# A change to a kernel

A Trainium2 kernel in raw Bass. Each change is traced through the code before it is run; then its result is given, and at the end why.

## The inputs

From the reference program:

~~~python
kernel_name = 'mk_decoder_preln_d1_seqx_r8_d90bc3'
~~~

The reference program's inputs, by name, type and shape:

~~~text
x: float32 [64, 64, 128]
ctx_1024: float32 [64, 64, 128]
L0_attn_W_DQ: float32 [128, 32]
L0_attn_b_DQ: float32 [32]
L0_attn_W_UQ: float32 [32, 1024]
L0_attn_b_UQ: float32 [1024]
L0_attn_W_DKV: float32 [128, 32]
L0_attn_b_DKV: float32 [32]
L0_attn_W_UK: float32 [32, 1024]
L0_attn_b_UK: float32 [1024]
L0_attn_W_UV: float32 [32, 1024]
L0_attn_b_UV: float32 [1024]
L0_attn_W_QR: float32 [32, 256]
L0_attn_b_QR: float32 [256]
L0_attn_W_KR: float32 [128, 32]
L0_attn_b_KR: float32 [32]
L0_attn_W_O: float32 [1024, 128]
L0_attn_b_O: float32 [128]
L0_xattn_Wg: float32 [128, 8]
L0_xattn_bg: float32 [8]
L0_xattn_W1: float32 [8, 128, 512]
L0_xattn_b1: float32 [8, 512]
L0_xattn_W2: float32 [8, 512, 128]
L0_xattn_b2: float32 [8, 128]
L0_ffn_gate_w: float32 [32, 128]
L0_ffn_gate_bias: float32 [32]
L0_ffn_w_gate: float32 [32, 64, 128]
L0_ffn_w_up: float32 [32, 64, 128]
L0_ffn_w_down: float32 [32, 128, 64]
L0_ffn_sh_gate: float32 [128, 128]
L0_ffn_sh_up: float32 [128, 128]
L0_ffn_sh_down: float32 [128, 128]
~~~

## The kernel

This version passes the check below. Parts that the changes do not touch are left out, as marked.

~~~python
import math
from contextlib import ExitStack
import concourse.bass as bass
from concourse import mybir
F32 = mybir.dt.float32
F32R = mybir.dt.float32r
U32 = mybir.dt.uint32
I32 = mybir.dt.int32
ALU = mybir.AluOpType
ACT = mybir.ActivationFunctionType
AX = mybir.AxisListType
ds = bass.ds
P = 128
T, D = 4096, 128
NT = T // P
ST = 512
NS = T // ST
TPS = ST // P
S = 64
SPT = P // S
H, DK, DC, DR = 8, 128, 32, 32
QR = DC + 1
KV = DC + DR
HP = H // 2
KR = S + QR
# ... lines 26 to 31 left out
NP2 = E2 // 2
NC2 = NP2 + 1
GR, GE, TOPG = 8, 4, 4
NG = NC2 // 4 * 3 + 1
NP = 6
FB2 = (0, 1, 4, 5)
# ... lines 38 to 52 stand in the diff
SM_SCALE = 1.0 / math.sqrt(DK + DR)
HUGE = 1e30
LAG1, NB1, RB1, WB, XB, BB = 4, 6, 4, 3, 3, 6
LAG2, RB2, CB2, TB2 = 3, 4, 10, 6
BEHIND, EARLY = 5, 5
SC = 4
# ... lines 59 to 64 left out
def steps_at(i, p):
    steps = [(name, 1) for name, s in FIRST.items() if divmod(s, NC2) == (i, p)]
    return steps + [(name, j) for name, s in SLOTS.items() if name not in ("accS", "tp", "x2")
                    for j in [i + 1 if s >= 0 else i + 2] if s % NC2 == p and 2 <= j < NS]
def weighted_at():
    steps, done = {}, 0
    for n in range(NS * NC2):
        left = NS * NC2 - 1 - n
        last = max(1, done, n + 1 - min(BEHIND, left))
        steps[n], done = range(done, last), last
    assert done == NS * NC2
# ... lines 76 to 87 left out
def decoder_kernel(nc, x, ctx_in, W_DQ, b_DQ, W_UQ, b_UQ, W_DKV, b_DKV, W_UK, b_UK, W_UV, b_UV, W_QR, b_QR,
                   W_KR, b_KR, W_O, b_O, Wg, bg, W1, b1, W2, b2, gate_w, gate_bias, w_gate, w_up, w_down,
# ... lines 90 to 97 left out
    xs = nc.dram_tensor("x_sorted", (NBK * ST, D), F32, kind="Internal").ap()
    ys = nc.dram_tensor("y_sorted", (NBK * ST, D), F32, kind="Internal").ap()
    cs = nc.dram_tensor("c_rows", (NS, E2, ST), F32, kind="Internal").ap()
    xs_v, ys_v = (z.rearrange("(b p t) d -> b p t d", p=P, t=TPS) for z in (xs, ys))
    with ExitStack() as stack:
# ... lines 103 to 105 left out
        bank = [stack.enter_context(nc.psum_tensor(f"bank{i}", [P, 512], F32)) for i in range(4)]
# ... lines 107 to 110 left out
        x_all = sb("x_all", [P, NT, D])
# ... lines 112 to 115 left out
        before = sb("before", [P, GR, GR])
# ... lines 117 to 128 left out
        with ExitStack() as outer:
# ... lines 130 to 132 left out
            Nov = sb("Nov", [P, 2, D])
            obz, obb = (sb(n, [P, D]) for n in ("obz", "obb"))
# ... lines 135 to 137 left out
            bkv = sb("bkv", [2 * KV, 1])
# ... lines 139 to 157 left out
            ctxb = a("ctxb", [P, NS, TPS, P])
            cxT = a("cxT", [P, 2, 2, ST])
            lgT = a("lgT", [P, NQ, 2 * P])
            wq_a, wk_a, wv_a = (a(n, [QR, H, DK]) for n in ("wq_a", "wk_a", "wv_a"))
            wqr_a = a("wqr_a", [QR, H, DR])
            wo_a = a("wo_a", [P, H, D])
            hq = a("hq", [P, H, S])
            hk = a("hk", [P, H, DC])
            hkb = a("hkb", [P, H, 1])
            hv = a("hv", [P, H, DC])
            hvb = a("hvb", [P, H, DC])
            wdq_f, wkv_f = a("wdq_f", [P, KR]), a("wkv_f", [P, 2 * KV])
            b1f = a("b1f", [NC1, P])
            gwf = a("gwf", [E2, D])
            bo_row = a("bo_row", [1, D])
# ... lines 173 to 176 left out
            b2r = a("b2r", [E1, D])
            xn = a("xn", [P, 2, TPS, D])
            xnh, xnl = (a(n, [P, ST], F32R) for n in ("xnh", "xnl"))
            cq = a("cq", [KR, 2, ST])
            kvS = a("kvS", [2 * KV, 2, ST], F32R)
            ckvD = a("ckvD", [DC, 2, TPS * SPT, 2, S])
            kst = a("kst", [KR, 2, HP, ST])
            smax, ssum, rden = (a(n, [P, NP, H, 1]) for n in ("smax", "ssum", "rden"))
            sm = a("sm", [P, NP, H * S])
            ph = a("ph", [P, H * S])
# ... lines 187 to 189 left out
            xsb = a("xsb", [P, SC, D])
        late = stack.enter_context(ExitStack())
        bcb = allocator(late)("bcb", [P, NP2, ST])
        with ExitStack() as st:
            a = allocator(st)
            W1h, W1l, W2h, W2l = (a(n, [P, 2, F1], F32R) for n in ("W1h", "W1l", "W2h", "W2l"))
            xg = a("xg", [P, XB, TPS, D])
            xh, xl = (a(n, [P, 2, ST], F32R) for n in ("xh", "xl"))
# ... lines 198 to 200 left out
            ysb = a("ysb", [P, 2, TPS, D])
        with ExitStack() as st:
# ... lines 203 to 206 left out
            yg = a("yg", [P, 2, TPS, 2, D])
# ... lines 208 to 217 left out
            xnp = a("xnp", [P, TPS, D])
# ... lines 219 to 233 left out
        s_rope, s_bias, s_wo = (sem(n) for n in ("rope_in", "head_biases_in", "wo_in"))
        s_xin = [sem(f"x_in{i}") for i in range(3)]
# ... lines 236 to 250 left out
        s_shift, s_exp1 = sem("router1_shifted"), sem("router1_exp")
        s_picked, s_rank, s_pos, s_eb = (
            sem(n) for n in ("router1_picked", "router1_ranks", "router1_positions", "block_experts"))
        s_rows, s_rowsS = sem("rows_spread"), sem("rows_read")
        s_hps, s_hqk, s_hv = (sem(n) for n in ("heads_transposed", "hq_and_hk", "hv"))
        s_gps, s_G, s_ops, s_N = (sem(n) for n in ("absorbed", "absorbed_read", "out_products", "out_products_read"))
# ... lines 257 to 263 stand in the diff
        F = {n: sem("f2_" + n) for n in (
            "up gate act rc t dn accS tp x2 cmb1 cmb bst pstat prstd pnb pxn pxT_ps fxh xT fxl lg lgS back sc cw c_ps cT "
            "chain").split()}
        s_cs = sem("c_rows_out")
        s_bc = [sem(f"c_broadcast{g}") for g in range(4)]
        s_out = sem("out_done")
# ... lines 270 to 286 left out
        def _(sp):
            def load_x(part):
                t = (slice(0, 8), slice(8, 16), slice(16, NT))[part]
                sp.dma_start(x_all[:, t, :], x_v[:, t, :]).then_inc(s_xin[part], 16)
            def load_ctx(i):
                sp.dma_start(ctxb[:, i, :, :], ctx_v[:, i * TPS:(i + 1) * TPS, :]).then_inc(s_ctx[i // 2], 16)
            for dst, w in ((wq_a, W_UQ), (wk_a, W_UK), (wv_a, W_UV)):
                sp.dma_start(dst[0:DC, :, :], w.rearrange("c (h k) -> c h k", h=H)).then_inc(s_heads, 16)
            load_x(0)
            sp.dma_start(wqr_a[0:DC, :, :], W_QR.rearrange("c (h r) -> c h r", h=H)).then_inc(s_rope, 16)
            sp.dma_start(wqr_a[DC:QR, :, :], b_QR.rearrange("(o h r) -> o h r", o=1, h=H)).then_inc(s_rope, 16)
# ... lines 298 to 311 stand in the diff
                         wraw[:, WB - 1, 0, :].unsqueeze(1).to_broadcast([P, NBK, F1])).then_inc(s_zero, 16)
            sp.wait_ge(s_eb, 1)
            def load_raw(g):
                if g == NG - 1:
                    for n, sh in enumerate((sh_gate, sh_up, sh_down)):
                        sp.dma_start(f2_raw(g)[:, n, :], sh).then_inc(s_late, 16)
# ... lines 318 to 323 left out
                sp.dma_start(dst, src).then_inc(s_late, 16)
            def load_expert(b):
                if b == WB - 1:
                    sp.wait_ge(s_zero, 16)
                if b >= WB:
                    sp.wait_ge(B["w1l"], b - WB + 1)
                    sp.wait_ge(B["w2l"], b - WB + 1)
                if b >= BB:
                    sp.wait_ge(B["yT"], b - BB + 1)
                e = sp.value_load(ebi[0:1, b:b + 1], min_val=0, max_val=E1 - 1)
                sp.dma_start(wraw[:, b % WB, 0, :].unsqueeze(1),
                             W1[ds(e, 1), :, :].rearrange("e d f -> d e f")).then_inc(s_w[b % WB], 16)
                sp.dma_start(wraw[:, b % WB, 1, :].rearrange("p (c d) -> p c d", c=FB).unsqueeze(1),
                             W2[ds(e, 1), :, :].rearrange("e (c p) d -> p e c d", p=P)).then_inc(s_w[b % WB], 16)
                sp.dma_start(bcur[:, b % BB, :].unsqueeze(1), bT[:, ds(e, 1), :]).then_inc(s_w[b % WB], 16)
            def load_sorted(b):
                if b >= XB:
                    sp.wait_ge(B["xT_ps"], b - XB + 1)
                sp.dma_start(xg[:, b % XB, :, :], xs_v[b]).then_inc(s_xg[b % XB], 16)
            def store_sorted(b):
                sp.wait_ge(B["ysb"], b + 1)
                sp.dma_start(ys_v[b], ysb[:, b % 2, :, :]).then_inc(s_y[b % 2], 16)
            for b in range(WB):
                load_expert(b)
            for i in range(SC):
                sp.wait_ge(s_sc[i], NT // SC * 32)
# ... lines 350 to 362 left out
            def store_out(i):
                sp.wait_ge(F["x2"], i + 1)
                sp.dma_start(out_v[:, i * TPS:(i + 1) * TPS, :], x_all[:, i * TPS:(i + 1) * TPS, :]).then_inc(s_out, 16)
            def spread_c(j):
                sp.wait_ge(F["cT"], j + 1)
                for t in range(TPS):
                    sp.dma_start(cs[j][:, t * P:(t + 1) * P], cT[t * E2:(t + 1) * E2, :]).then_inc(s_cs, 16)
                sp.wait_ge(s_cs, 16 * TPS * (j + 1))
                rows = cs[j].rearrange("(k q) t -> q k t", q=2)
                for g in range(NBG):
                    at = slice(g * BG, (g + 1) * BG)
                    if j >= 1:
                        sp.wait_ge(F["t"], (j - 1) * NC2 + g * BG + 12)
                    before_it = j * NBG // 4 + g // 4
                    if before_it >= 1:
                        sp.wait_ge(s_bc[g % 4], 32 * before_it)
                    for q in range(2):
                        sp.dma_start(bcb[q * I2:(q + 1) * I2, at, :],
                                     rows[q:q + 1, at, :].to_broadcast([I2, BG, ST])).then_inc(s_bc[g % 4], 16)
            spread_c(0)
            for j in range(1, NS):
# ... lines 384 to 386 left out
            store_out(NS - 2)
            store_out(NS - 1)
            sp.wait_ge(s_out, 16 * NS)
        @block.gpsimd
        def _(pool):
            ch = Chain(pool, s_pchain)
            def split(high, low, src):
                ch.done(pool.tensor_scalar(high, src, 1.0, 0.0, ALU.mult, ALU.add))
# ... lines 395 to 404 left out
            biases = [(bkv[r * KV:r * KV + DC, :], col(b_DKV)) for r in range(2)]
            biases += [(bkv[r * KV + DC:(r + 1) * KV, :], col(b_KR)) for r in range(2)]
# ... lines 407 to 409 left out
            def rstd1(part):
                pool.wait_ge(s_stat, part + 1)
                t = slice(*PARTS[part])
                pool.tensor_tensor(mv1[:, t, 1], mv1[:, t, 1], mhalf[:, t], ALU.pow).then_inc(s_pow, 1)
            rstd1(0)
            rstd1(1)
# ... lines 416 to 419 left out
            rstd1(2)
# ... lines 421 to 437 left out
            def normalise_p(n):
                pool.wait_ge(A["rden"], n + 1)
                at = sm[:, n % NP, :].rearrange("p (h t) -> p h t", h=H)
                pool.tensor_tensor(at, at, rden[:, n % NP, :, :].to_broadcast([P, H, S]), ALU.mult)\
# ... lines 442 to 454 left out
            def router1_positions():
                pool.wait_ge(s_cnt, 1)
                pool.wait_ge(s_base, 1)
                ch.done(pool.tensor_tensor(pa[:, :, :], pa[:, :, :], nbase[:, :].unsqueeze(2).to_broadcast([P, E1, NT]),
                                           ALU.add))
                for c, chosen in enumerate((pick, pick2)):
                    ch.done(pool.tensor_tensor(chosen[:, :, :], pa[:, :, :].rearrange("p e t -> p t e"),
                                               chosen[:, :, :], ALU.mult))
                    ch.done(pool.tensor_tensor(fold[:, :, :], chosen[:, :, 0:4], chosen[:, :, 4:8], ALU.add))
# ... lines 464 to 481 stand in the diff
            def w_high(b, part):
                if part == 0:
                    pool.wait_ge(s_w[b % WB], 48 * (b // WB + 1))
                if part == 0 and b >= 2:
                    pool.wait_ge(B["up"], FB * (b - 1))
                if part == 1 and b >= 2:
                    pool.wait_ge(B["dn"], FB * (b - 1))
                pool.tensor_scalar((W1h, W2h)[part][:, b % 2, :], wraw[:, b % WB, part, :], 1.0, 0.0, ALU.mult,
                                   ALU.add).then_inc(B[("w1h", "w2h")[part]], 1)
# ... lines 491 to 495 left out
            for n in range(NCB):
# ... lines 497 to 506 left out
                pool.tensor_scalar(h1h[:, n % NB1, :], r1[:, n % RB1, :], 1.0, 0.0, ALU.mult, ALU.add)\
# ... lines 508 to 518 left out
            def rstd(j):
                pool.wait_ge(F["pstat"], j + 1)
                pool.tensor_tensor(mvp[:, :, 1], mvp[:, :, 1], meps[:, :], ALU.add).then_inc(F["prstd"], 1)
# ... lines 522 to 530 left out
            for i in range(NS):
                for p in range(NC2):
# ... lines 533 to 535 left out
                    if i + 2 < NS and p % 2 == 0 and p < 8:
                        gather(i + 2, p // 2)
        @block.scalar
        def _(act):
            def copy(dst, src):
                return act.activation(dst, src, ACT.Copy)
            for dst, b in ((wq_a, b_UQ), (wk_a, b_UK), (wv_a, b_UV)):
                act.dma_start(dst[DC:QR, :, :], b.rearrange("(o h k) -> o h k", o=1, h=H)).then_inc(s_heads, 16)
            wkv_v = wkv_f[:, :].rearrange("p (r k) -> p r k", r=2)
            for dst, src in ((wdq_f[:, 0:DC], W_DQ), (wdq_f[:, S:S + DC], W_DQ),
                             (wkv_v[:, :, 0:DC], W_DKV.unsqueeze(1).to_broadcast([P, 2, DC])),
                             (wkv_v[:, :, DC:KV], W_KR.unsqueeze(1).to_broadcast([P, 2, DR]))):
# ... lines 548 to 550 left out
            heads = [bank[3 + n][:, 0:H * QR].rearrange("p (h c) -> p h c", h=H) for n in range(3)]
# ... lines 552 to 563 left out
            def spread_rows():
# ... lines 565 to 568 left out
                copy(bT[:, :, FB:FB + 1], bank[0][:, 192:192 + E1].unsqueeze(2))
# ... lines 570 to 573 left out
            def out_absorbed():
                act.wait_ge(s_ops, 1)
                copy(Nov[:, :, :], bank[5][:, 0:2 * D].rearrange("p (k d) -> p k d", k=2))
                copy(obz[:, :], bank[5][:, 2 * D:3 * D]).then_inc(s_N, 1)
            def out_bias():
                act.wait_ge(s_ops, 2)
                copy(obb[:, :], bank[0][:, 3 * D:4 * D]).then_inc(s_N, 1)
            def normalise1(m, t):
                if m >= 2 and t == 0:
                    act.wait_ge(A["xT"], m - 1)
                at = m * TPS + t
                for part, (first, _) in enumerate(PARTS):
                    if at == first:
                        act.wait_ge(s_rstd1, part + 1)
                ins = act.activation(xn[:, m % 2, t, :], x_all[:, at, :], ACT.Identity, bias=nm1[:, at:at + 1],
                                     scale=mv1[:, at, 1:2])
                if t == TPS - 1:
                    ins.then_inc(A["xn"], 1)
            def head(name, m, part):
                q = m % 2
                if name == "xn":
                    normalise1(m, part)
                if name == "xh":
                    act.wait_ge(A["xT"], m + 1)
                    if m >= 1:
                        act.wait_ge(A["cq_ps"], m)
                    copy(xnh[:, :], bank[1][:, :]).then_inc(A["xh"], 1)
                if name == "kvS":
# ... lines 602 to 608 stand in the diff
                if name == "cqS":
                    act.wait_ge(A["cq_ps"], m + 1)
                    if m >= 2:
                        act.wait_ge(A["s_ps"], (m - 1) * TPS)
                    act.activation(cq[:, q, :], bank[3][0:KR, :], ACT.Identity, bias=bq[:, :]).then_inc(A["cq"], 1)
                if name == "kst":
                    act.wait_ge(A["k_ps"], m * HP + part + 1)
                    if m >= 2 and part == 0:
                        act.wait_ge(A["s_ps"], (m - 1) * TPS)
                    act.activation(kst[:, q, part, :], bank[2 + part % 2][0:KR, :], ACT.Identity,
                                   bias=kb[0:KR, part:part + 1]).then_inc(A["kst"], 1)
                if name == "vh":
                    act.wait_ge(A["v_ps"], m + 1)
                    if m == 0:
                        act.wait_ge(s_vzero, 1)
                    if m >= 2:
                        act.wait_ge(A["u_ps"], (m - 1) * TPS)
                    vp = bank[1][:, 0:TPS * SPT * DC].rearrange("p (b c) -> p b c", c=DC)
                    for j in range(2):
                        at = slice(j * S, (j + 1) * S)
                        ins = copy(vf[at, q, :, j, :], vp[at, :, :])
                    ins.then_inc(A["vh"], 1)
            def exponent(n):
                act.wait_ge(A["sm"], n + 1)
                at = sm[:, n % NP, :]
                act.activation(at, at, ACT.Exp, scale=SM_SCALE).then_inc(A["exp"], 1)
            def transposed_p(n):
                act.wait_ge(A["pT_ps"], n + 1)
                if n >= 1:
                    act.wait_ge(A["u_ps"], n)
                copy(ph[:, :], bank[6][:, :]).then_inc(A["ph"], 1)
# ... lines 640 to 644 left out
            for n in range(-LEAD, NT + TAIL):
                if n == -8:
                    absorbed()
                for step in head_steps(n, ("vh", "kst", "kvS", "cqS", "xh", "xn")):
                    head(*step)
# ... lines 650 to 661 left out
                if 0 <= n - LAG["exp"] < NT:
                    exponent(n - LAG["exp"])
# ... lines 664 to 666 left out
            def sorted_high(b):
# ... lines 668 to 670 left out
                copy(xh[:, b % 2, :], bank[6][:, :]).then_inc(B["xh"], 1)
            def y_out(b):
# ... lines 673 to 675 left out
                act.activation(yT[:, b % 2, :], bank[2 + b % 2][:, :], ACT.Identity, bias=bcur[:, b % BB, FB:FB + 1])\
# ... lines 677 to 683 left out
            for n in range(NCB + LAG1 + 3):
# ... lines 685 to 698 left out
                act.activation(r1[:, n % RB1, :], gate_bank1(n)[:, :], ACT.Relu, bias=bcur[:, b % BB, c:c + 1])\
                    .then_inc(B["r"], 1)
            def normalise(j):
# ... lines 702 to 704 left out
                for t in range(TPS):
                    ins = act.activation(xnp[:, t, :], x_all[:, j * TPS + t, :], ACT.Identity, bias=nb[:, t, :],
                                         scale=mvp[:, t, 1:2])
                ins.then_inc(F["pxn"], 1)
            def prep_x(j):
                act.wait_ge(F["pxT_ps"], j + 1)
                copy(fxh[:, (j % 2) * ST:(j % 2 + 1) * ST], bank[7][:, :]).then_inc(F["fxh"], 1)
                copy(xTt[:, :], bank[7][:, :]).then_inc(F["xT"], 1)
# ... lines 713 to 747 left out
            for i in range(NS):
# ... lines 749 to 765 left out
            acc_out(NS - 1)
        @block.vector
        def _(dve):
# ... lines 769 to 775 left out
            def statistics(first, last):
                for t in range(first, last):
                    ins = dve.bn_stats(st6[:, t, :], x_all[:, t, :])
                ch.done(ins)
                for t in range(first, last):
                    ins = dve.bn_aggr(mv1[:, t, :], st6[:, t, :])
                ch.done(ins)
            def variance_eps(part):
                t = slice(*PARTS[part])
                ts(mv1[:, t, 1], mv1[:, t, 1], EPS, None, ALU.add).then_inc(s_stat, 1)
            def negated_mean1(part):
                dve.wait_ge(s_pow, part + 1)
                t = slice(*PARTS[part])
                dve.scalar_tensor_tensor(nm1[:, t], mv1[:, t, 0], -1.0, mv1[:, t, 1], ALU.mult, ALU.mult)\
                    .then_inc(s_rstd1, 1)
            dve.wait_ge(s_hps, 2)
            heads_k = bank[4][:, 0:H * QR].rearrange("p (h c) -> p h c", h=H)
            dve.tensor_copy(hk[:, :, :], heads_k[:, :, 0:DC])
            dve.tensor_copy(hkb[:, :, :], heads_k[:, :, DC:QR]).then_inc(s_hqk, 1)
            dve.wait_ge(s_xin[0], 16)
            statistics(0, 4)
            variance_eps(0)
            statistics(4, 8)
            negated_mean1(0)
            variance_eps(1)
            negated_mean1(1)
            dve.wait_ge(s_xin[1], 16)
            statistics(8, 16)
            variance_eps(2)
            def keys_low():
                dve.wait_ge(s_G, 1)
                tt(GB[0:KV, :, :, :].rearrange("p k j c -> p j k c"),
                   bank[3][0:KV, :].rearrange("p (j k c) -> p j k c", j=2, k=HP),
                   GA[0:KV, :, :, :].rearrange("p k j c -> p j k c").bitcast(F32), ALU.subtract).then_inc(s_gb, 1)
            def out_bias():
                dve.wait_ge(s_small, N_SMALL)
# ... lines 812 to 826 stand in the diff
                    dve.wait_ge(s_lg1, q - 1)
                dve.tensor_copy(cxT[:, q % 2, :, :], pair_banks[:, :, :]).then_inc(s_cxT, 1)
            rev_b = rev[:, :].unsqueeze(1).to_broadcast([P, NT, E1])
            def reach_top(dst, values, top):
                ch.done(dve.tensor_reduce(top[:, :, :], values, AX.X, ALU.max))
                ch.done(tt(dst[:, :, :], values, top[:, :, :].to_broadcast([P, NT, E1]), ALU.is_equal))
# ... lines 833 to 835 left out
            def only_first(dst, k):
                ch.done(tt(dst[:, :, :], dst[:, :, :], k[:, :, :].to_broadcast([P, NT, E1]), ALU.is_equal))
            counts = bank[0][:, NT * E1:2 * NT * E1]
            within = bank[0][:, 0:NT * E1]
            def router1_pick():
                dve.wait_ge(s_rowsS, 1)
                dve.wait_ge(s_consts, N_CONSTS)
                for half in range(2):
                    dve.wait_ge(s_back, half + 1)
                    t = slice(half * NT // 2, (half + 1) * NT // 2)
                    tt(lgt[:, t, :], pair_banks[:, half, :].rearrange("p (t c) -> p t c", c=DC)[:, :, 0:E1],
                       bgb[:, :].unsqueeze(1).to_broadcast([P, NT // 2, E1]), ALU.add).then_inc(s_lgt, 1)
# ... lines 848 to 850 left out
            def router1_pick2():
                only_first(pick, key)
                ch.done(dve.scalar_tensor_tensor(pick2[:, :, :], pick[:, :, :], -HUGE, lgt[:, :, :], ALU.mult, ALU.add))
                reach_top(pick2, pick2[:, :, :], second)
            def router1_picked():
                first_key(pick2, key)
                only_first(pick2, key)
                tt(lgt[:, :, :], pick[:, :, :], pick2[:, :, :], ALU.add).then_inc(s_picked, 1)
                tt(second[:, :, :], second[:, :, :], best[:, :, :], ALU.subtract).then_inc(s_shift, 1)
            def router1_counts():
                dve.wait_ge(s_rank, 1)
                ch.done(dve.tensor_tensor_scan(cum[:, 1:1 + E1 * NT], counts,
                                               lgt[:, :, :].rearrange("p t e -> p (t e)"), 0.0, ALU.add, ALU.bypass))
                tt(pa[:, :, :].rearrange("p e t -> p (e t)"), within, cum[:, 0:E1 * NT], ALU.add).then_inc(s_cnt, 1)
            def router1_bases():
# ... lines 866 to 868 left out
                ch.done(tt(cmp8[:, :, :], ninc[:, :].unsqueeze(2).to_broadcast([P, E1, E1]),
                           thr[:, :].unsqueeze(1).to_broadcast([P, E1, E1]), ALU.is_gt))
                ch.done(dve.tensor_reduce(nblk[:, :], cmp8[:, :, :], AX.X, ALU.add))
                ch.done(tt(cmp8[:, :, :], nblk[:, :].unsqueeze(1).to_broadcast([P, E1, E1]), before[:, :, :], ALU.mult))
                ch.done(dve.tensor_reduce(nexc[:, :], cmp8[:, :, :], AX.X, ALU.add))
                dve.scalar_tensor_tensor(nbase[:, :], nexc[:, :], float(ST), starts, ALU.mult, ALU.subtract)\
                    .then_inc(s_base, 1)
            def router1_blocks():
                ch.done(tt(ninc[:, :], nexc[:, :], nblk[:, :], ALU.add))
                ch.done(tt(cmpb[:, :, :], ninc[:, :].unsqueeze(1).to_broadcast([P, NBK, E1]),
                           blk[:, :].unsqueeze(2).to_broadcast([P, NBK, E1]), ALU.is_le))
                ch.done(dve.tensor_reduce(ebf[:, :], cmpb[:, :, :], AX.X, ALU.add))
                ch.done(ts(ebf[:, :], ebf[:, :], float(E1 - 1), None, ALU.min))
                dve.tensor_copy(ebi[:, :], ebf[:, :]).then_inc(s_eb, 1)
            def router1_weights():
                dve.wait_ge(s_exp1, 1)
                ch.done(ts(key[:, :, :], second[:, :, :], 1.0, None, ALU.add))
                ch.done(dve.reciprocal(wts[:, :, 0:1], key[:, :, :]))
                ch.done(tt(wts[:, :, 1:2], wts[:, :, 0:1], second[:, :, :], ALU.mult))
            def router1(n):
# ... lines 889 to 894 left out
                if n == 4:
                    router1_picked()
                if n == 6:
                    router1_bases()
                if n == 10:
                    router1_blocks()
# ... lines 901 to 908 stand in the diff
            def head(name, m, part):
                q = m % 2
                if name == "xl":
# ... lines 912 to 918 stand in the diff
            def residual1(n):
                dve.wait_ge(A["xo"], n // TPS + 1)
                dve.wait_ge(A["o_ps"], n + 1)
                xr = x_all[:, n, :]
                tt(xr, xr, bank[0][:, 0:D], ALU.add).then_inc(A["x1"], 1)
            def scaled(m):
# ... lines 925 to 927 left out
                ts(xsb[:, m % SC, :], x_all[:, m, :], mva[:, m % 8, 0:1], mva[:, m % 8, 1:2],
                   ALU.subtract, ALU.mult).then_inc(A["xs"], 1)
            def summed(n):
                b = n % NP
                dve.wait_ge(A["exp"], n + 1)
                dve.tensor_reduce(ssum[:, b, :, :], sm[:, b, :].rearrange("p (h t) -> p h t", h=H), AX.X, ALU.add)\
                    .then_inc(A["sum"], 1)
            def maximum(n):
# ... lines 936 to 938 left out
                dve.wait_ge(A["s_ps"], n + 1)
                dve.tensor_reduce(top, banked, AX.X, ALU.max).then_inc(A["max"], 1)
                dve.wait_ge(A["max"], n + 1)
                if n >= NP:
                    dve.wait_ge(A["pT_ps"], n - NP + 1)
                tt(sm[:, b, :].rearrange("p (j k t) -> p j k t", j=2, k=HP), banked, top.to_broadcast([P, 2, HP, S]),
                   ALU.subtract).then_inc(A["sm"], 1)
            for n in range(-LEAD, NT + TAIL):
                if n == -8:
                    keys_low()
                    negated_mean1(2)
                o, u, m = n - LAG["out"], n - LAG["sum"], n - LAG["xs"]
                if n == 6:
# ... lines 952 to 962 stand in the diff
                    scaled(m)
                if 0 <= o < NT:
                    dve.wait_ge(A["x1"], o + 1)
                    dve.bn_stats(st6a[:, o % 2, :], x_all[:, o, :]).then_inc(A["bst"], 1)
                if 0 <= u < NT:
                    dve.wait_ge(A["sum"], u + 1)
                    dve.reciprocal(rden[:, u % NP, :, :], ssum[:, u % NP, :, :]).then_inc(A["rden"], 1)
                    if u >= NV:
                        dve.wait_ge(A["rden"], u + 1)
                        at = sm[:, u % NP, :].rearrange("p (h t) -> p h t", h=H)
                        tt(at, at, rden[:, u % NP, :, :].to_broadcast([P, H, S]), ALU.mult).then_inc(A["pv"], 1)
                if 0 <= o < NT:
                    dve.wait_ge(A["bst"], o + 1)
                    dve.bn_aggr(mva[:, o % 8, :], st6a[:, o % 2, :]).then_inc(A["mva"], 1)
                    if o % 2 == 1:
                        dve.wait_ge(A["mva"], o + 1)
                        at = mva[:, (o - 1) % 8:(o - 1) % 8 + 2, 1]
# ... lines 980 to 992 stand in the diff
                tt(xl[:, b % 2, :], bank[6][:, :], xh[:, b % 2, :].bitcast(F32), ALU.subtract).then_inc(B["xl"], 1)
            def w1_low(b):
                dve.wait_ge(B["w1h"], b + 1)
                tt(W1l[:, b % 2, :], wraw[:, b % WB, 0, :], W1h[:, b % 2, :].bitcast(F32), ALU.subtract)\
                    .then_inc(B["w1l"], 1)
            w1_low(0)
# ... lines 999 to 1020 left out
            def combine(j, h):
                dve.wait_ge(s_yg[j % 2][h], 64 * (j // 2 + 1))
                for c in range(2):
                    if c == 1:
                        dve.wait_ge(F["cmb1"], 2 * j + h + 1)
                    for t in (2 * h, 2 * h + 1):
                        xr = x_all[:, j * TPS + t, :]
                        ins = dve.scalar_tensor_tensor(xr, yg[:, j % 2, t, c, :], wts[:, j * TPS + t, c:c + 1], xr,
                                                       ALU.mult, ALU.add)
                    ins.then_inc(F[("cmb1", "cmb")[c]], 1)
                dve.wait_ge(F["cmb"], 2 * j + h + 1)
                for t in (2 * h, 2 * h + 1):
                    ins = dve.bn_stats(st6p[:, t, :], x_all[:, j * TPS + t, :])
# ... lines 1034 to 1047 left out
            def low_x(j):
                dve.wait_ge(F["fxh"], j + 1)
                dve.wait_ge(F["xT"], j + 1)
                at = slice((j % 2) * ST, (j % 2 + 1) * ST)
                tt(fxl[:, at], bank[7][:, :], fxh[:, at].bitcast(F32), ALU.subtract).then_inc(F["fxl"], 1)
            def residual(j):
                dve.wait_ge(F["tp"], j + 1)
                xr = x_all[:, j * TPS:(j + 1) * TPS, :]
                tt(xr, xr, bank[7][:, :].rearrange("p (t d) -> p t d", t=TPS), ALU.add).then_inc(F["x2"], 1)
            def route_groups(j):
                dve.wait_ge(F["sc"], j + 1)
                pc.done(tt(sb_s[:, :, :], scores[:, :, :], gbias[:, :].unsqueeze(1).to_broadcast([P, TPS, E2]), ALU.add))
                v = sb_s[:, :, :].rearrange("p t (g e) -> p (t g) e", e=GE)
                tt(pairs[:, :, 0:3], v[:, :, 0:3], v[:, :, 1:4], ALU.add)
                tt(pairs[:, :, 3:5], v[:, :, 0:2], v[:, :, 2:4], ALU.add)
                pc.done(tt(pairs[:, :, 5:6], v[:, :, 0:1], v[:, :, 3:4], ALU.add))
                pc.done(dve.tensor_reduce(gsc[:, :, :].rearrange("p t g -> p (t g)"), pairs[:, :, :], AX.X, ALU.max))
            def route_rank(j):
# ... lines 1066 to 1074 left out
                pc.done(tt(msk[:, :, :].rearrange("p t (g e) -> p (t g) e", e=GE),
                           sb_s[:, :, :].rearrange("p t (g e) -> p (t g) e", e=GE),
                           grep[:, :, :].rearrange("p t g -> p (t g)").unsqueeze(2).to_broadcast([P, TPS * GR, GE]),
# ... lines 1078 to 1087 left out
            def route_weights(j):
                pc.done(tt(rep[:, :, :], rep[:, :, :], msk[:, :, :], ALU.not_equal))
                pc.done(tt(rep[:, :, :], rep[:, :, :], scores[:, :, :], ALU.mult))
                pc.done(dve.tensor_reduce(csum[:, :, :], rep[:, :, :], AX.X, ALU.add))
                pc.done(ts(csum[:, :, :], csum[:, :, :], 1e-20, None, ALU.add))
# ... lines 1093 to 1095 left out
                dve.scalar_tensor_tensor(cw[:, :, :], rep[:, :, :], SCALE2,
                                         csum[:, :, :].to_broadcast([P, TPS, E2]), ALU.mult, ALU.mult)\
# ... lines 1098 to 1132 left out
            for i in range(NS):
# ... lines 1134 to 1144 left out
            residual(NS - 1)
        @block.tensor
        def _(pe):
            mm = pe.matmul
            def transpose(dst, src):
                n = src.shape[0]
                return pe.transpose(dst, src, ident[0:n, 0:n])
            def unread(where, count):
# ... lines 1153 to 1165 stand in the diff
                    mm(bank[3][r * S:r * S + DC, h * S:(h + 1) * S], hk[:, h, :], hq[:, h, :], start=True, stop=True)
            pe.wait_ge(s_rope, 16 * 2)
            for h in range(H):
                for r in range(2):
                    mm(bank[3][r * S + DC:(r + 1) * S, h * S:(h + 1) * S], wqr_a[:, h, :], ident[0:QR, 0:S],
                       start=True, stop=True)
            for h in range(H):
# ... lines 1173 to 1179 stand in the diff
                for at, r in ((64, gbrow), (48, brow)):
                    mm(bank[0][:, at:at + r.shape[1]], ones_r[:, :], r[:, :], start=True, stop=True)
                transpose(bank[0][:, 0:NC1], b1f[:, :])
                transpose(bank[0][:, 192:192 + E1], b2r[:, :])
                transpose(bank[0][:, 128:128 + E2], gwf[:, :]).then_inc(s_rows, 1)
            def context(q):
# ... lines 1186 to 1211 left out
            def out_absorbed():
                pe.wait_ge(s_hv, 1)
                pe.wait_ge(s_wo, 16)
                pe.wait_ge(s_G, 2)
                for h in range(H):
                    at = slice(h % 4 * DC, (h % 4 + 1) * DC)
                    mm(bank[5][at, h // 4 * D:(h // 4 + 1) * D], hv[:, h, :], wo_a[:, h, :], start=True, stop=True)
                for h in range(H):
                    at = slice(h % 4 * DC, (h % 4 + 1) * DC)
                    ins = mm(bank[5][at, 2 * D:3 * D], hvb[:, h, :], wo_a[:, h, :], start=(h < 4), stop=(h >= 4))
                ins.then_inc(s_ops, 1)
            def out_bias():
# ... lines 1224 to 1226 left out
                mm(bank[0][:, 3 * D:4 * D], onesM[:, :], obz[:, :], start=True, stop=True).then_inc(s_ops, 1)
            def ranks():
                pe.wait_ge(s_picked, 1)
                pe.wait_ge(s_N, 2)
# ... lines 1231 to 1233 left out
            def three(dst, wh, wl, xh, xl, start=True, stop=True):
                mm(dst, wh, xh, start=start, stop=False)
                mm(dst, wh, xl, start=False, stop=False)
                return mm(dst, wl, xh, start=False, stop=stop)
            def blocks(ap, b):
                return ap.rearrange("p (c b s) -> p c b s", b=SPT, s=S)[:, :, b, :]
            def head(name, m, part):
                q = m % 2
                if name == "xT":
                    pe.wait_ge(A["xn"], m + 1)
                    if m >= 2:
                        pe.wait_ge(A["vh"], m - 1)
                    for t in range(TPS):
                        ins = transpose(bank[1][:, t * P:(t + 1) * P], xn[:, q, t, :])
                    ins.then_inc(A["xT"], 1)
                if name == "kv":
                    pe.wait_ge(A["xl"], m + 1)
                    if m == 0:
                        pe.wait_ge(s_gsplit, 1)
                    if m >= 1:
                        pe.wait_ge(A["kst"], (m - 1) * HP + 3)
                    three(bank[2][:, :], wkvh[:, :], wkvl[:, :], xnh[:, :], xnl[:, :]).then_inc(A["kv_ps"], 1)
                if name == "cq":
                    if m >= 1:
                        pe.wait_ge(A["kst"], m * HP)
                    three(bank[3][0:KR, :], wdqh[:, :], wdql[:, :], xnh[:, :], xnl[:, :]).then_inc(A["cq_ps"], 1)
                if name == "keys":
                    if part == 0:
                        pe.wait_ge(A["kv"], m + 1)
                        if m == 0:
                            pe.wait_ge(s_gb, 1)
                    if part == 1:
                        pe.wait_ge(A["cq"], m + 1)
                    if part >= 2:
                        pe.wait_ge(A["kst"], m * HP + part - 1)
                    dst = bank[2 + part % 2][0:KR, :]
                    for g, start in ((GA, True), (GB, False)):
                        ins = mm(dst, g[:, part, :, :].rearrange("p j c -> p (j c)")[:, 0:KR], kvS[:, q, :],
                                 start=start, stop=not start)
                    ins.then_inc(A["k_ps"], 1)
                if name == "v":
                    pe.wait_ge(A["kvh"], m + 1)
                    pe.wait_ge(A["xl"], min(m + 2, NS))
                    for b in range(TPS * SPT):
                        ins = transpose(bank[1][:, b * DC:(b + 1) * DC],
                                        ckvD[:, q, b, :, :].rearrange("p j s -> p (j s)"))
                    ins.then_inc(A["v_ps"], 1)
            def output(n):
# ... lines 1282 to 1286 left out
                for c in range(2):
                    ins = mm(bank[0][:, 0:D], uS[:, c, :], Nov[:, c, :], start=(c == 0), stop=(c == 1))
                ins.then_inc(A["o_ps"], 1)
            def transposed_p(n):
                if n < NV:
                    pe.wait_ge(A["p"], n + 1)
                else:
                    pe.wait_ge(A["pv"], n - NV + 1)
                if n == 0:
                    pe.wait_ge(s_lgt, 1)
                if n >= 1:
                    pe.wait_ge(A["ph"], n)
                for c in range(H // 2):
                    ins = transpose(bank[6][:, c * P:(c + 1) * P], sm[:, n % NP, c * P:(c + 1) * P])
                ins.then_inc(A["pT_ps"], 1)
            def values(n):
                m, t = n // TPS, n % TPS
                if t == 0:
                    pe.wait_ge(A["vh"], m + 1)
                pe.wait_ge(A["ph"], n + 1)
                if n == 0:
                    pe.wait_ge(s_N, 2)
# ... lines 1309 to 1311 left out
                for b in range(SPT):
                    for c in range(2):
                        p_c = ph[:, :].rearrange("p (k c b s) -> p k c b s", c=2, b=SPT, s=S)[:, :, c, b, :]
# ... lines 1315 to 1318 left out
            def score(n):
                m, t = n // TPS, n % TPS
                if t == 0:
                    pe.wait_ge(A["kst"], (m + 1) * HP)
                    pe.wait_ge(A["cq"], m + 1)
                if n == 0:
                    pe.wait_ge(s_G, 2)
                    pe.wait_ge(s_N, 1)
                if n >= 1:
                    pe.wait_ge(A["sm"], n)
                for b in range(SPT):
                    at = slice(t * P + b * S, t * P + (b + 1) * S)
                    for j in range(2):
                        rows = slice(j * S, j * S + QR)
                        ins = mm(score_banks[b * S:(b + 1) * S, j, 0:HP * S].rearrange("p (k t) -> p k t", k=HP),
                                 cq[rows, m % 2, at], kst[rows, m % 2, :, at], start=True, stop=True)
                ins.then_inc(A["s_ps"], 1)
            for n in range(-LEAD, NT + TAIL):
# ... lines 1337 to 1340 left out
                for step in head_steps(n, ("xT", "kv", "cq", "keys", "v")):
                    head(*step)
# ... lines 1343 to 1347 left out
                    logits1(CTX["product"].index(n))
                if n in CTX["back"]:
                    logits_back(CTX["back"].index(n))
                if n in CTX["turn"]:
                    context(CTX["turn"].index(n))
                if n == -6:
# ... lines 1354 to 1359 stand in the diff
                    ranks()
            pe.wait_ge(A["x1"], NT)
            for m in range(NT - 6, NT):
                pe.wait_ge(s_sc[m % SC], 32 * (m // SC + 1))
                for c in range(9):
                    mm(bank[0][:, c % 3 * D:(c % 3 + 1) * D], tri[:, :], onesM[:, :], start=True, stop=True)
            def to_features(b):
                pe.wait_ge(s_xg[b % XB], 16 * (b // XB + 1))
                if b >= 1:
                    pe.wait_ge(B["xl"], b)
# ... lines 1370 to 1372 left out
            def expert_up(n):
                b, c = n // FB, n % FB
                if c == 0:
                    pe.wait_ge(B["xl"], b + 1)
# ... lines 1377 to 1380 left out
                three(gate_bank1(n)[:, :], W1h[:, b % 2, at], W1l[:, b % 2, at], xh[:, b % 2, :], xl[:, b % 2, :])\
# ... lines 1382 to 1439 left out
            def to_tokens(j):
                pe.wait_ge(F["accS"], j + 1)
                if j + 2 < NS:
# ... lines 1443 to 1453 left out
            def prep_logits(j):
                pe.wait_ge(F["xT"], j + 1)
# ... lines 1456 to 1476 left out
            for i in range(NS):
# ... lines 1478 to 1495 left out
            for n in range(NS * NC2 - LAG2, NS * NC2):
                for m in steps[n]:
                    down_product(m)
            to_tokens(NS - 1)
# ... lines 1500 to 1518 left out
~~~

## The check

Each version is built for the chip and then run in the instruction-level simulator with its race detector on. The run must end, and the outputs must be finite and agree with the reference within bounds. A version can fail by a data race, a semaphore race, a deadlock, NaN or inf, wrong values, a read of memory that it has not written, or a refusal by the build. The simulator fills memory that was never written with NaN and refuses most reads of bytes that still belong to an earlier tile.

## Change 1, to the kernel above

~~~diff
--- before.py
+++ after.py
@@ -38,15 +38,16 @@
 SCALE2 = 2.5
 EPS = 1e-5
 HEAD = dict(xn=((-12, 0), (-11, 1), (-9, 2), (-9, 3)), xT=((-7, 0),), xh=((-6, 0),), xl=((-6, 0),), kv=((-5, 0),),
-            cq=((-5, 0),), kvS=((-4, 0),), cqS=((-3, 0),), kvlo=((-3, 0),),
+            cq=((-5, 0),), kvS=((-4, 0),), cqS=((-3, 0),), kvlo=((-4, 0),),
             keys=((-3, 0), (-3, 1), (-2, 2), (-2, 3)), kst=((-2, 0), (-2, 1), (-1, 2), (-1, 3)), v=((0, 0),), vh=((1, 0),))
 LAG = dict(exp=1, sum=2, norm=3, pT=4, u=5, out=6, rstd=7, xs=9, scatter=9)
 LEAD = 12
 TAIL = 10
+PB = 4
 NV = NT - 3
 NQ = 4
 CTX = dict(turn=(-6, -4, -3, -2), copy=(-4, -3, -2, -1), product=(-3, -2, -1, 0), read=(-2, -1, 0, 1), back=(1, 2))
-PARTS = ((0, 4), (4, 8), (8, 16), (16, 24), (24, 32))
+PARTS = ((0, 4), (4, 8), (8, 16), (16, 32))
 def head_steps(n, names):
     return [(name, (n - offset) // TPS, part) for name in names for offset, part in HEAD[name]
             if (n - offset) % TPS == 0 and 0 <= (n - offset) // TPS < NS]
@@ -257,7 +258,7 @@
         s_gsplit, s_gb, s_orow, s_cnt = sem("attn_weights_split"), sem("keys_low"), sem("orow"), sem("counts_read")
         s_f2ps, s_f2h, s_f2l = sem("f2_transposed"), sem("f2_high"), sem("f2_low")
         A = {n: sem("at_" + n) for n in (
-            "xn xo xT xh xl kv_ps kvh kv cq_ps cq k_ps kst v_ps vh s_ps max sm exp sum rden p pv pT_ps ph "
+            "xn xo xT xh xl kv_ps kvs kvh kv cq_ps cq k_ps kst v_ps vh s_ps max sm exp sum rden p pv pT_ps ph "
             "u_ps uh o_ps x1 bst mva eps rstd xs").split()}
         B = {n: sem("f1_" + n) for n in (
             "xT_ps xh xl up r hh hl dn yT yt_ps ysb w1h w1l w2h w2l").split()}
@@ -298,14 +299,14 @@
             load_x(1)
             for i in range(0, 4):
                 load_ctx(i)
-            sp.dma_start(wo_a[:, :, :], W_O.rearrange("(h k) d -> k h d", h=H)).then_inc(s_wo, 16)
             for dst, src in ((wg_a[:, 0:E1], Wg), (brow[:, :], row(bg)), (gbrow[:, :], row(gate_bias)),
                              (b1f[:, :], b1.rearrange("e (b p) -> (e b) p", p=P)), (gwf[:, :], gate_w),
                              (b2r[:, :], b2), (bo_row[:, :], row(b_O))):
                 sp.dma_start(dst, src).then_inc(s_small, 16)
+            load_x(2)
+            sp.dma_start(wo_a[:, :, :], W_O.rearrange("(h k) d -> k h d", h=H)).then_inc(s_wo, 16)
             for i in range(4, NS):
                 load_ctx(i)
-            load_x(2)
             sp.wait_ge(s_ctx[NQ - 1], 32)
             sp.wait_ge(s_zsrc, 1)
             sp.dma_start(xs_v.rearrange("b p t d -> p b (t d)"),
@@ -464,18 +465,23 @@
                     ch.done(pool.tensor_tensor(fold[:, :, 0:2], fold[:, :, 0:2], fold[:, :, 2:4], ALU.add))
                     ch.done(pool.tensor_tensor(posf[:, :, c:c + 1], fold[:, :, 0:1], fold[:, :, 1:2], ALU.add))
                 pool.tensor_copy(posi[:, :, :], posf[:, :, :]).then_inc(s_pos, 1)
+            def add_out_bias(m):
+                pool.wait_ge(A["xn"], m + 1)
+                xr = x_all[:, m * TPS:(m + 1) * TPS, :]
+                pool.tensor_tensor(xr, xr, obb[:, :].unsqueeze(1).to_broadcast([P, TPS, D]), ALU.add).then_inc(A["xo"], 1)
             for n in range(NT + TAIL):
                 m = n - LAG["norm"]
                 if 0 <= m < NV:
                     normalise_p(m)
-                if n == 1:
-                    rstd1(3)
-                if n == 7:
-                    rstd1(4)
-                    router1_positions()
+                if n == 4:
+                    pool.wait_ge(s_N, 2)
+                if 4 <= n < 4 + PB:
+                    add_out_bias(n - 4)
                 m = n - LAG["rstd"]
                 if 0 <= m < NT and m % 2 == 1:
                     rstd_pair(m)
+                if n == 7:
+                    router1_positions()
                 m = n - LAG["scatter"]
                 if 0 <= m < NT:
                     scatter(m)
@@ -602,7 +608,7 @@
                     act.wait_ge(A["kv_ps"], m + 1)
                     if m == 0:
                         act.wait_ge(s_bias, N_BIAS)
-                    act.activation(kvS[:, q, :], bank[2][:, :], ACT.Identity, bias=bkv[:, :])
+                    act.activation(kvS[:, q, :], bank[2][:, :], ACT.Identity, bias=bkv[:, :]).then_inc(A["kvs"], 1)
                     act.activation(ckvD[:, q, :, :, :], bank[2][0:DC, :].rearrange("p (b s) -> p b s", s=S).unsqueeze(2)
                                    .to_broadcast([DC, TPS * SPT, 2, S]), ACT.Identity, bias=bkv[0:DC, :])\
                         .then_inc(A["kvh"], 1)
@@ -812,15 +818,14 @@
                 dve.wait_ge(s_N, 1)
                 tt(obz[0:1, :], obz[0:1, :], bo_row[:, :], ALU.add).then_inc(s_orow, 1)
             def statistics_rest(n):
+                if n == -4:
+                    dve.wait_ge(s_xin[2], 16)
+                if -4 <= n <= -1:
+                    statistics(32 + 4 * n, 36 + 4 * n)
                 if n == -1:
-                    dve.wait_ge(s_xin[2], 16)
-                if n in (-1, 0, 5, 6):
-                    first = {-1: 16, 0: 20, 5: 24, 6: 28}[n]
-                    statistics(first, first + 4)
-                if n in (0, 6):
-                    variance_eps(3 if n == 0 else 4)
-                if n in (3, 8):
-                    negated_mean1(3 if n == 3 else 4)
+                    variance_eps(3)
+                if n == 2:
+                    negated_mean1(3)
             def context(q):
                 dve.wait_ge(s_ctp, q + 1)
                 if q >= 2:
@@ -901,8 +906,6 @@
                 if n == NT + 2:
                     router1_weights()
             def add_out_bias(m):
-                if m == 0:
-                    dve.wait_ge(s_N, 2)
                 dve.wait_ge(A["xn"], m + 1)
                 xr = x_all[:, m * TPS:(m + 1) * TPS, :]
                 tt(xr, xr, obb[:, :].unsqueeze(1).to_broadcast([P, TPS, D]), ALU.add).then_inc(A["xo"], 1)
@@ -912,7 +915,7 @@
                     dve.wait_ge(A["xh"], m + 1)
                     tt(xnl[:, :], bank[1][:, :], xnh[:, :].bitcast(F32), ALU.subtract).then_inc(A["xl"], 1)
                 if name == "kvlo":
-                    dve.wait_ge(A["kvh"], m + 1)
+                    dve.wait_ge(A["kvs"], m + 1)
                     at = kvS[KV:2 * KV, q, :]
                     dve.scalar_tensor_tensor(at, bank[2][KV:2 * KV, :], bkv[KV:2 * KV, :], at.bitcast(F32),
                                              ALU.add, ALU.subtract).then_inc(A["kv"], 1)
@@ -952,11 +955,6 @@
                     router1_counts()
                 if 0 <= o < NT:
                     residual1(o)
-                if n == 0:
-                    head("kvlo", 1, 0)
-                for name, j, part in head_steps(n, ("kvlo",)):
-                    if j != 1:
-                        head(name, j, part)
                 if 0 <= u < NT:
                     summed(u)
                 if 0 <= m < NT:
@@ -980,13 +978,13 @@
                         ts(at, at, EPS, None, ALU.add).then_inc(A["eps"], 1)
                 if 0 <= n < NT:
                     maximum(n)
-                for step in head_steps(n, ("xl",)):
+                for step in head_steps(n, ("xl", "kvlo")):
                     head(*step)
                 if n in CTX["copy"]:
                     context(CTX["copy"].index(n))
                 statistics_rest(n)
                 router1(n)
-                if n % TPS == 0 and 4 <= n < NT + 4:
+                if n % TPS == 0 and PB <= (n - 4) // TPS < NS:
                     add_out_bias((n - 4) // TPS)
             def sorted_low(b):
                 dve.wait_ge(B["xh"], b + 1)
@@ -1153,13 +1151,13 @@
                 for _ in range(count):
                     mm(where[:, 0:P], ident[:, :], ident[:, :], start=True, stop=True)
             pe.wait_ge(s_ident, 1)
-            unread(bank[6], 14)
+            unread(bank[6], 5)
             pe.wait_ge(s_heads, 16 * 6)
             for n, w in enumerate((wq_a, wk_a, wv_a)):
                 for h in range(H):
                     ins = transpose(bank[3 + n][:, h * QR:(h + 1) * QR], w[:, h, :])
                 ins.then_inc(s_hps, 1)
-            unread(bank[6], 4)
+            unread(bank[6], 2)
             pe.wait_ge(s_hqk, 2)
             for h in range(H):
                 for r in range(2):
@@ -1173,7 +1171,7 @@
                 j, k = h // HP, h % HP
                 ins = mm(bank[4][j * S:(j + 1) * S, k:k + 1], hq[:, h, :], hkb[:, h, :], start=True, stop=True)
             ins.then_inc(s_gps, 1)
-            unread(bank[6], 8)
+            unread(bank[6], 3)
             def spread_rows():
                 pe.wait_ge(s_consts, 3)
                 pe.wait_ge(s_small, N_SMALL)
@@ -1354,6 +1352,8 @@
                     spread_rows()
                 if n == -3:
                     out_absorbed()
+                if n == 2:
+                    unread(bank[0], 4)
                 if n == 3:
                     out_bias()
                 if n == 5:
~~~

### Trace

1. Hunks in order.
 - HEAD/PARTS: `kvlo` moves from offset -3 to -4. `PB = 4` is new. PARTS shrinks from 5 parts to 4, the last being (16, 32).
 - Semaphores: `kvs` is added to A.
 - SP: `load_x(2)` moves ahead of `wo_a` and ctx 4..7.
 - Pool: `add_out_bias` is added at n = 4..7, reading obb and writing x_all. `rstd1(3)` at n == 1 and `rstd1(4)` at n == 7 go. `router1_positions` now follows `rstd_pair`.
 - ACT: the kvS activation increments `kvs`.
 - DVE `statistics_rest`: tiles 16..31 at n = -4..-1, `variance_eps(3)` at -1, `negated_mean1(3)` at 2.
 - DVE `add_out_bias`: the s_N wait goes and the range starts at m = 4.
 - DVE `kvlo`: waits on `kvs`, and is issued after `xl`.
 - PE: filler counts on bank 6 are reduced, and `unread(bank[0], 4)` is added at n == 2.

2. SP loads. s_xin[2], s_wo, s_small and s_ctx are separate semaphores, and each keeps its number of increments. load_x(2) still increments s_xin[2] by 16, and DVE waits for 16 at n = -4. The wait `s_ctx[NQ - 1], 32` needs contexts 6 and 7, both issued before it. The reorder closes.

3. Statistics. n = -4 gives statistics(16, 20), -3 gives (20, 24), -2 gives (24, 28), -1 gives (28, 32). All 16 remaining tiles are covered before `variance_eps(3)`. Its slice is 16..31, and its increment takes s_stat from 3 to 4. The ch.done calls inside statistics precede the variance add. This producer side is complete.

4. Who consumes s_stat = 4? `rstd1(part)` waits `s_stat, part + 1`, applies the pow to `mv1[:, t, 1]` and increments `s_pow` by 1. The printed calls after the change are `rstd1(0)`, `rstd1(1)` and `rstd1(2)`, so s_pow reaches 3. DVE at n = 2 runs `negated_mean1(3)`, which waits `s_pow, part + 1` = 4.

5. Can a left-out line supply the fourth increment? In the passing version the calls for parts 3 and 4 stood in the Pool loop, at n = 1 and n = 7. An extra hidden call for part 3 would have applied the -1/2 power twice to tiles 16..23 and raised s_pow early, so the passing arithmetic argues against one. The hunk offsets agree: old 298 is new 299 and old 464 is new 465, so nothing was inserted between those hunks. The new Pool loop is printed whole: normalise_p, the s_N wait, add_out_bias, rstd_pair, router1_positions, scatter. None calls rstd1. The later `rstd(j)` increments F["prstd"], a different semaphore. So s_pow stays at 3.

6. What the block at n = 2 stops. DVE waits at the end of iteration 2 and never issues `maximum(3)`, so A["sm"] stops at 3 (n = 0, 1, 2). PE's score(4) would wait for A["sm"] >= 4. ACT's exponent(3) waits for A["sm"] >= 4. ACT's normalise1 at tile 16 needs s_rstd1 >= 4, which only negated_mean1(3) gives. Pool's normalise_p(3) waits for A["rden"] >= 4, which also comes from the blocked DVE. No engine can release s_pow. This stall holds on every schedule.

7. `kvlo` and bank 2. ACT issues two reads of bank 2 for m = 0: kvS over 128 rows, then ckvD over rows 0..31, ending with A["kvh"]. DVE now starts after `kvs`, reading bank 2 rows 64..127 (KV = 64). Those are other quadrants than ckvD's rows 0..31, and the Trainium skill's PSUM page says different quadrants of one bank may be accessed together. The kvS rows DVE rewrites are finished by `kvs`. This pair is clean.

8. Is PE still held behind ckvD? `keys` part 0 waits `A["kv"], m + 1` and writes `bank[2][0:KR]`, rows 0..96. Formerly kv implied kvh; now it implies only kvs. For m = 0 the first write comes at n = -3. Before it PE runs xT(1), whose wait A["xn"] >= 2 is met by ACT work of n = -5. The `A["cq"]` wait, which does come after ckvD on ACT's queue, belongs to part 1. So no printed wait orders part 0's write against ckvD's read of rows 0..31. ckvD covers 1024 elements per partition and kvlo 512, so overlap is plausible. PE context lines and lines 1337-1340 are left out and could add an order. This is a real data race suspicion, dependent on unseen waits and timing.

9. Pool bias add. At n = 4 Pool waits s_N >= 2, so the obz and obb copies are complete. m = 0 waits A["xn"] >= 1; m = 3 at n = 7 waits xn >= 4. The operands are SBUF, so they are legal for Pool. DVE starts at m = 4 when n = 20. A["xo"] now has two incrementing engines: Pool gives 1..4 and DVE 5..8. DVE's m = 4 comes after residual1(14) at n = 20, whose xo wait needs 4, so Pool's four are already counted. DVE's own reads of obb are covered transitively through that xo.
 residual1(0) at n = 6 waits for xo >= 1, from Pool n = 4. Pool iteration 4 before it needs normalise_p(1), whose inputs come from earlier DVE work. No cycle lies there.

10. PE fillers. `unread(bank[0], 4)` at n == 2 writes columns 0..127 of bank 0. Those columns had earlier held part of the spread rows, read by ACT. The PE wait after that read stands in unseen lines. The later out_bias uses columns 384..511. The shorter bank 6 fillers only change timing.

11. Weighing. The missing `rstd1(3)` is certain: `negated_mean1(3)` asks for 4 where only 3 increments exist. The keys/ckvD race at m = 0 would come earlier in time, but rests on overlap and hidden waits. The forecast is a hang with DVE waiting on s_pow, with the bank 2 race as the main alternative.

Verdict before the run: it deadlocks (chance of passing: 3 in 100).

### Result

The version failed with a data race.

~~~text
PsumBankConflict: PSUM bank conflict (core 0): PE WRITE(bank2) and the earlier Activation READ(bank2) both use PSUM bank 2, partitions 0-31, and nothing orders them: the earlier instruction is Activation instruction #24 and engine PE is only synchronized with Activation instructions through #23.
Prior Instruction I-2150 : ACT Activation out=[dt.float32@ckvD_set:[[2048, 32], [1, 1024]]] in=[dt.float32@bank2_set:[[512, 32], [64, 8], [0, 2], [1, 64]], dt.float32@bkv_set:[[1, 32], [1, 1]], 1, 0] func=ActivationFunctionType.Identity  update:S[at_kvh]++1
Current Instruction I-6641 :  PE Matmult wait:S[keys_low]>=1 out=[dt.float32@bank2_set:[[512, 97], [1, 512]]] in=[dt.float32r@kvS_set:[[1024, 128], [1, 512]], dt.float32r@GA_set:[[512, 128], [1, 97]]] start_tensor_calc=True stop_tensor_calc=False tile_size=(128, 128) tile_position=(0, 0) 
~~~

## Trying a fix

Step 8: ACT I-2150 is `ckvD`, Activation #24; `kvs` rides on #23. PE's I-6641 is `keys` part 0, writing bank2 partitions 0-96. It must wait for `A["kvh"]`. Steps 4 and 5 also hold: `s_pow` needs `rstd1(3)` before `negated_mean1(3)` at n = 2.

~~~diff
--- before.py
+++ after.py
@@ -474,4 +474,6 @@
                 if 0 <= m < NV:
                     normalise_p(m)
+                if n == 1:
+                    rstd1(3)
                 if n == 4:
                     pool.wait_ge(s_N, 2)
@@ -1259,4 +1261,5 @@
                     if part == 0:
                         pe.wait_ge(A["kv"], m + 1)
+                        pe.wait_ge(A["kvh"], m + 1)
                         if m == 0:
                             pe.wait_ge(s_gb, 1)
~~~

The `kvh` wait puts every `keys` part 0 behind both ACT reads, while `kvlo` still starts at `kvs`. ACT's `ckvD` needs nothing from those keys, so no cycle forms. `rstd1(3)` needs `s_stat` 4 from DVE n = -1 and lifts `s_pow` to 4; Pool has no `normalise_p` before n = 3. The main risk is a further order lost in left-out lines, perhaps around the bank 0 filler or the moved bias add. Chance of passing: 85 in 100.

The patched version passed the check.

The pass confirms the two edits together; neither was run alone, and no chip run was made. The patch cures: the `kvh` wait keeps `keys` part 0 from overlapping ckvD, while `kvlo` still starts at `kvs`. Waiting for `kvh` in `kvlo` would also order the pair, but would give up that early start. The forecast's word on the bank 0 filler is a guess resting in part on left-out lines.

## Why change 1 failed

Two engines on one PSUM bank and quadrant must be kept apart; the Trainium skill's PSUM page gives the rule. Before the change `kvlo` waited on `A["kvh"]`, so PE's wait on `A["kv"]` also proved ckvD finished.

The code leaves the order open on a chip too: if the accesses overlap, the page gives a `PSUM_COLLISION` and wrong data, and a matmul that comes first gives ckvD wrong input. No chip run shows it.

The second fault's rule is that a wait for a count needs that many increments that do not themselves depend on it. `negated_mean1(3)` asked `s_pow` for 4 with three printed increments. The race report came before that could show.

The trace in hindsight. Step 8 found the pair, the rows and the lost edge, and step 11 put it below the hang. It was discounted because it "rests on overlap and hidden waits". Overlap was the wrong test: the detector asks whether anything orders the accesses. Of the waits printed at part 0, `kv` carries only `kvs`, and `s_gb` comes from DVE's `keys_low`, behind `s_G`, neither tied to ckvD; the `cq` wait comes at part 1. The race lies at n = -3, the stall at n = 2, so ranking by which is met first favours the race.

The hang of steps 4 to 6 is real by the printed code, since `negated_mean1(3)` needs 4 and three `rstd1` calls remain; the patched version adds the fourth. No version with the `kvh` wait alone was run, so the hang itself was not seen. Step 7's pair on separate quadrants was not reported.

To carry over. When a wait is moved to an earlier increment on the producing engine, list every later instruction of that engine that the old increment covered, and check each against the downstream engines that relied on it through the chain. Rank an unordered pair of two engines on one PSUM bank and quadrant at the place the program reaches it, without asking whether the timings overlap.
